# A change to a kernel

A Trainium2 kernel in raw Bass. Each change is traced through the code before it is run; then its result is given, and at the end why.

## The inputs

From the reference program:

~~~python
kernel_name = 'mk_seq_preln_d1_jaxref_r8_1d0f19'
_drawn_inputs = setup_inputs
def setup_inputs(seed: int=0):
    np.random.seed(seed)
    _w = jnp.asarray
    def _L0_attn_setup():
        import jax, jax.numpy as jnp
        import numpy as np
        B, T, D, H = (2, 256, 128, 16)
        DH = D // H
        ROPE_BASE = 10000.0
        def _rope(Xh, cos, sin):
            x0 = Xh[..., 0::2]
            x1 = Xh[..., 1::2]
            r0 = cos * x0 - sin * x1
            r1 = sin * x0 + cos * x1
            return jnp.stack((r0, r1), axis=-1).reshape(Xh.shape)
        key = jax.random.key(seed)
        ks = jax.random.split(key, 5)
        s = 1.0 / np.sqrt(D)
        return {'X': jax.random.normal(ks[0], (B, T, D), dtype=jnp.float32), 'W_q': jax.random.normal(ks[1], (D, D), dtype=jnp.float32) * s, 'W_k': jax.random.normal(ks[2], (D, D), dtype=jnp.float32) * s, 'W_v': jax.random.normal(ks[3], (D, D), dtype=jnp.float32) * s, 'W_o': jax.random.normal(ks[4], (D, D), dtype=jnp.float32) * s}
    _L0_attn_in = _L0_attn_setup()
    def _L0_ffn_setup():
        import jax, jax.numpy as jnp
        import numpy as np
        DIM = 128
        HIDDEN = 384
        SCALE = 1.0 / 127.0
        def _dequant(w_int, dtype):
            return w_int.astype(dtype) * jnp.asarray(SCALE, dtype)
        key = jax.random.key(seed)
        k_x, k_g, k_u, k_d = jax.random.split(key, 4)
        x = jax.random.normal(k_x, (4, 256, DIM), dtype=jnp.float32)
        w_gate = jax.random.randint(k_g, (HIDDEN, DIM), -127, 128, dtype=jnp.int32)
        w_up = jax.random.randint(k_u, (HIDDEN, DIM), -127, 128, dtype=jnp.int32)
        w_down = jax.random.randint(k_d, (DIM, HIDDEN), -127, 128, dtype=jnp.int32)
        return {'x': x, 'w_gate': w_gate, 'w_up': w_up, 'w_down': w_down}
    _L0_ffn_in = _L0_ffn_setup()
    _d = {'L0_attn_X': _L0_attn_in['X'], 'L0_attn_W_q': _L0_attn_in['W_q'], 'L0_attn_W_k': _L0_attn_in['W_k'], 'L0_attn_W_v': _L0_attn_in['W_v'], 'L0_attn_W_o': _L0_attn_in['W_o'], 'L0_ffn_w_gate': _L0_ffn_in['w_gate'], 'L0_ffn_w_up': _L0_ffn_in['w_up'], 'L0_ffn_w_down': _L0_ffn_in['w_down']}
    _x0 = _d['L0_attn_X']
    _d['L0_attn_X'] = jax.random.normal(jax.random.fold_in(jax.random.key(seed), 1), (4, 512, 128), dtype=_x0.dtype)
    del _x0
    return _d
def setup_inputs(seed=0):
    import zlib
    import numpy as np
    out = dict(_drawn_inputs(seed))
    spreads = {}
    factors = {}
    for name, (base, spread) in spreads.items():
        noise = np.random.default_rng([zlib.crc32(name.encode()), seed]).standard_normal(out[name].shape)
        drawn = base * np.exp(spread * noise) if base else spread * noise
        out[name] = jnp.asarray(drawn.astype(out[name].dtype))
    for name, factor in factors.items():
        out[name] = (out[name] * factor).astype(out[name].dtype)
    return out
~~~

## The kernel

This version passes the check below. Parts that the changes do not touch are left out, as marked.

~~~python
from contextlib import ExitStack
import concourse.bass as bass
from concourse import mybir
B, T, D = 4, 512, 128
H, DH = 16, 8
P = 128
NB = T // P
HID = 384
NC = HID // P
UH = 4
G = H // UH
EPS = 1e-5
SCALE = float(DH) ** -0.5
W_SCALE = 1.0 / 127.0
MASKED = -1e30
RUNS = [(3, 0), (2, 1), (1, 2)]
# ... lines 17 to 50 stand in the diff
              ["causal0", "causal1", "causal2", "k_sum", "k_rest", "root2", "max", "k_last"],
# ... lines 52 to 58 stand in the diff
    F32, BF16, I32 = mybir.dt.float32, mybir.dt.bfloat16, mybir.dt.int32
    ALU, ACT, AX = mybir.AluOpType, mybir.ActivationFunctionType, mybir.AxisListType
    x_v = X_d.rearrange("b (i p) d -> b p i d", p=P)
    out_v = out_d.rearrange("b (i p) d -> b p i d", p=P)
    q_scr = nc.dram_tensor("q_scr", [B, D, TERMS, T], BF16, kind="Internal").ap()
    k_scr = nc.dram_tensor("k_scr", [B, D, TERMS, T], BF16, kind="Internal").ap()
    ctx = ExitStack()
    with ctx:
        def sb(name, shape, dt=F32):
            return ctx.enter_context(nc.sbuf_tensor(name, shape, dt))
        def sem(name):
            return ctx.enter_context(nc.semaphore(name))
        def bank(name):
            return ctx.enter_context(nc.psum_tensor(name, [P, T], F32))
        x_sb = sb("x_sb", [P, B * NB, D])
# ... lines 74 to 85 stand in the diff
        power = sb("power", [P, B * NB])
        xn, xnT = sb("xn", [P, B * NB, D]), sb("xnT", [P, B, T])
# ... lines 88 to 102 stand in the diff
        x2, xn2, xn2T = sb("x2", [P, NB, D]), sb("xn2", [P, NB, D]), sb("xn2T", [P, T])
        th, gated = sb("th", [P, T]), sb("gated", [P, T])
        hT = sb("hT", [P, NC, T])
        nat_b = [bank(f"nat{n}") for n in range(NAT_BANKS)]
        st_b = [bank(f"st{n}") for n in range(ST_BANKS)]
        o_b = bank("o")
        m_b = [bank("misc0"), bank("misc1")]
        wo_b, x2t_b = (st_b[0], st_b[1]), (nat_b[2], o_b)
# ... lines 111 to 121 stand in the diff
        xt_done, proj_done = sem("xt_done"), sem("proj_done")
        v_done = sem("v_done")
        wo_done, x2t_done, gu_done, down_done = sem("wo_done"), sem("x2t_done"), sem("gu_done"), sem("down_done")
        picked = sem("picked")
        max_done, rot_done, const_done = sem("max_done"), sem("rot_done"), sem("const_done")
        ln1, ln2, xn_done, xn2_done = sem("ln1"), sem("ln2"), sem("xn_done"), sem("xn2_done")
        ot_done, denom_done, onat_done, oT_done = sem("ot_done"), sem("denom_done"), sem("onat_done"), sem("oT_done")
        x2_done = sem("x2_done")
        gated_done, h_done, y_done = sem("gated_done"), sem("h_done"), sem("y_done")
        dve_in = sem("dve_in")
# ... lines 132 to 188 stand in the diff
                pe.wait_ge(const_done, 1)
                pe.wait_ge(mp, n)
                pe.transpose(m_b[0][:, 0:P // 2].bitcast(BF16), m_pad[:, :], ident16[:, :]).then_inc(mt_done, 1)
            def four_T(out, src, done):
                for i in range(NB):
                    mm = pe.transpose(out[:, P * i:P * i + P], src(i), ident[:, :])
# ... lines 195 to 200 left out
            def project(b, n):
                pe.matmul(m_b[PROJ_BANK[n]][:, :], w_proj[:, n, :], xnT[:, b, :], start=True,
                          stop=True).then_inc(proj_done, 1)
# ... lines 204 to 212 stand in the diff
                for i in range(NB):
                    mm = pe.matmul(m_b[0][:, P * i:P * i + P], oT[:, P * i:P * i + P], w_proj[:, 5, :],
                                   start=True, stop=True)
                mm.then_inc(wo_done, 1)
            def xn2_T(b):
# ... lines 218 to 222 left out
            def down(b, i):
                if i == 0:
                    pe.wait_ge(h_done, NC * b + NC)
                for c in range(NC):
                    mm = pe.matmul(m_b[1][:, P * i:P * i + P], hT[:, c, P * i:P * i + P],
                                   w_ffn[:, 2, P * c:P * c + P], start=(c == 0), stop=(c == NC - 1))
                if i == NB - 1:
                    mm.then_inc(down_done, 1)
            def body(b, first, last):
                for g in range(G):
                    u = b * G + g
                    for p in range(POS):
# ... lines 235 to 244 stand in the diff
                        if p == MAX_AT:
                            if g == 0 and first:
                                pe.wait_ge(vc_done, 2)
                            if g == 0 and not first:
                                pe.wait_ge(vc_done, B)
# ... lines 250 to 311 left out
                        if turned_at(p):
                            back_, i = turned_at(p)
                            if not back_:
# ... lines 315 to 323 stand in the diff
            pe.wait_ge(clear_done, 3)
            keep_warm(0, nat_b[0])
# ... lines 326 to 331 left out
            pe.wait_ge(rot_done, 1)
            project(0, 2)
            pe.wait_ge(rot_done, 2)
            project(0, 3)
# ... lines 336 to 341 stand in the diff
                    mm = pe.matmul(pick_b[w][pair][:, :], pick[:, w, n, pair, :], parts[:, w, n, :],
                                   start=(n == 0), stop=(n == 2), skip_group_check=True)
# ... lines 344 to 356 stand in the diff
            values(1)
            body(0, True, False)
# ... lines 359 to 368 stand in the diff
                mm.then_inc(done, 1)
            for half in range(2):
                pe.wait_ge(oT_done, L + half + 1)
                for i in range(HB):
                    k = P * (HB * half + i)
                    mm = pe.matmul(wo_b[half][:, P * i:P * i + P], oT[:, k:k + P], w_proj[:, 5, :],
# ... lines 375 to 389 left out
            for half in range(2):
                pe.wait_ge(h_done, NC * (L + half + 1))
                for i in range(HB):
                    k = P * (HB * half + i)
                    for c in range(NC):
                        mm = pe.matmul(down_b[half][:, P * i:P * i + P], hT[:, c, k:k + P],
                                       w_ffn[:, 2, P * c:P * c + P], start=(c == 0), stop=(c == NC - 1))
                mm.then_inc(down_done, 1)
# ... lines 398 to 411 stand in the diff
                if step is not None:
                    last.then_inc(step, 1)
            def means(n, st, mv, step, tiles=NB):
# ... lines 415 to 417 left out
                for i in range(tiles):
                    last = dve.bn_aggr(mv(i), st(i))
# ... lines 420 to 461 left out
            def turn_back(k, n):
                dve.wait_ge(onat_done, n)
                dve.transpose(oT[:, 32 * k.start:32 * k.stop],
# ... lines 465 to 471 stand in the diff
                divide(t, ALL, 2 * b + t + 1)
            def add_x(b):
# ... lines 474 to 553 left out
            spread(lambda i: x_sb[:, NB + i, :], lambda i: stats[:, NB + i, :], None, HB)
            left(0)
# ... lines 556 to 565 stand in the diff
            with dve.Fori(1, B - 1) as b:
                body(b, False, False)
            body(B - 1, False, True)
            def half_of(t, half):
                return t[:, HT * half:HT * half + HT]
            def blocks(half):
# ... lines 572 to 578 stand in the diff
            invert(1, late, n + 1)
# ... lines 580 to 583 left out
            dve.wait_ge(stored, 16 * L)
# ... lines 585 to 608 left out
            for half in range(2):
                dve.wait_ge(down_done, L + half + 1)
                y = x2[:, blocks(half), :].rearrange("p i d -> p (i d)")
# ... lines 612 to 634 stand in the diff
                if n == 0 and not (isinstance(b, int) and b == 0):
                    act.wait_ge((scr_q, scr_k)[w], 16 * len(RUNS) * (b + 1))
                act.activation(parts[:, w, n, :], rest[:, w, :], ACT.Copy).then_inc(done, 1)
            def lay_values(b, first):
                act.wait_ge(vc_done, 1 if first else B)
# ... lines 640 to 650 stand in the diff
            def tanh(b, c):
                act.wait_ge(gu_done, 2 * (NC * b + c) + 1)
                act.activation(th[:, :], m_b[0][:, :], ACT.Tanh, scale=0.5).then_inc(tanh_done, 1)
            def body(b, first, last):
                for g in range(G):
                    u = b * G + g
                    for p in range(POS):
# ... lines 658 to 673 left out
                        if g >= 2 and first and p == ACT_AT["v"]:
                            v_copy(g)
# ... lines 676 to 687 stand in the diff
            heads_i = ident[:, 0:UH * DH].rearrange("p (a s i) -> p a s i", a=2, s=2)
            for t, both in enumerate(terms):
                for w in range(2):
# ... lines 691 to 698 stand in the diff
            act.wait_ge(c_in, 16)
            act.activation(mask16[:, :], mask, ACT.Copy).then_inc(const_done, 1)
# ... lines 701 to 713 stand in the diff
            body(0, True, False)
# ... lines 715 to 722 stand in the diff
            for half in range(2):
# ... lines 724 to 731 left out
        def _(pool):
            def wait(signal, n):
                if not isinstance(n, int):
                    n = pool.to_reg(n)
                    pool.wait_ge(clear_done, 1)
                pool.wait_ge(signal, n)
            def split_max(u, g):
                wait(max_done, NN * (u + 1))
                if not (isinstance(u, int) and u == 0):
                    wait(mt_done, u)
                pool.tensor_copy(m_parts[:, 0, :], m_row[:, g % 2, :]).then_inc(mp, 1)
                wait(mp, MP * u + 1)
                pool.tensor_tensor(m_rest[:, :], m_row[:, g % 2, :], m_parts[:, 0, :], ALU.subtract).then_inc(mp, 1)
                wait(mp, MP * u + 2)
                pool.tensor_copy(m_parts[:, 1, :], m_rest[:, :]).then_inc(mp, 1)
# ... lines 747 to 758 stand in the diff
                    wait(rot_done, 4 * b + 2 * w + 2)
                    if not (isinstance(b, int) and b == 0):
                        wait(done, n)
                    pool.tensor_tensor(q, rot[:, 2 * w, :], rot[:, 2 * w + 1, :], ALU.add).then_inc(done, 1)
# ... lines 763 to 798 left out
            def clear(t, value=0.0):
                pool.memset(t, value).then_inc(clear_done, 1)
            clear(power[:, :], -0.5)
# ... lines 802 to 820 stand in the diff
                wait(split[0], 2 * n + 2)
# ... lines 822 to 836 left out
        def _(sp):
            def store_run(b, w, run, rows=slice(0, D)):
                n, part = RUNS[run]
                t = sum(m for m, _ in RUNS[:run])
                src = (parts[rows, w, part:part + 1, :].broadcast_to([rows.stop - rows.start, n, T]) if w
                       else parts[rows, w, 0:n, :])
                sp.dma_start((q_scr, k_scr)[w][b, rows, t:t + n, :], src).then_inc((scr_q, scr_k)[w], 16)
            def scratch(b, w):
# ... lines 845 to 869 stand in the diff
                n = 16 * (b + 1) if isinstance(b, int) else sp.to_reg(16 * (b + 1))
                sp.wait_ge(c_in, 16)
# ... lines 872 to 890 stand in the diff
            sp.dma_start(ident[:, :], ident_d).then_inc(id_in, 16)
            sp.dma_start(w_proj[:, :, :], w_proj_d).then_inc(w_in, 16)
            sp.dma_start(const[:, :], const_d).then_inc(c_in, 16)
# ... lines 894 to 902 stand in the diff
                store_run(0, 1, 0, rows)
                sp.wait_ge(split[0], SPLIT)
                for run in range(len(RUNS)):
                    store_run(0, 0, run, rows)
                sp.wait_ge(split[1], 4)
# ... lines 908 to 917 stand in the diff
            body(B - 1, False, True)
            for half in range(2):
                k = slice(HB * half, HB * half + HB)
                sp.wait_ge(y_done, L + half + 1)
                sp.dma_start(out_v[L, :, k, :], x2[:, k, :]).then_inc(stored, 16)
            sp.wait_ge(stored, 16 * (L + 2))
def kernel(**inputs):
# ... lines 925 to 928 left out
    def turned(name, order=None):
        w = np.asarray(inputs[name])
# ... lines 931 to 938 stand in the diff
    angle = np.arange(T, dtype=np.float32)[None, :] * theta.astype(np.float32)[:, None]
    row = (np.arange(D) % DH) // 2
    sign = np.where(np.arange(D) % 2 == 0, -1.0, 1.0).astype(np.float32)[:, None]
    cos, sin = np.cos(angle)[row].astype(np.float32), (np.sin(angle)[row] * sign).astype(np.float32)
    arrays = {
        "x": np.ascontiguousarray(inputs["L0_attn_X"]),
# ... lines 945 to 951 stand in the diff
            for n, a in arrays.items()]
    args.append(nc.dram_tensor("out_0", (B, T, D), mb.dt.float32, kind="ExternalOutput").ap())
# ... lines 954 to 956 left out
~~~

## The check

Each version is built for the chip and then run in the instruction-level simulator with its race detector on. The run must end, and the outputs must be finite and agree with the reference within bounds. A version can fail by a data race, a semaphore race, a deadlock, NaN or inf, wrong values, a read of memory that it has not written, or a refusal by the build. The simulator fills memory that was never written with NaN and refuses most reads of bytes that still belong to an earlier tile. The race detector takes semaphore waits and drains, with what follows from them, as order. Queue order serves between TensorE's matmuls and transposes, except in the row-tile case below; on another engine it does not order a compute instruction's write after an earlier compute instruction's read, whatever the distance. It also counts as data races, when nothing orders them, two engines on one PSUM bank and 32-partition quadrant, reads included; two matmuls from different row tiles of one tiling mode into one bank and quadrant; and two Pool instructions in which different Q7 cores both read or both write the same 16 partitions, the cores being counted from each operand's start partition. A wait on an engine's compute instruction covers its earlier compute instructions. Most reads of SBUF or PSUM bytes last written under another tensor's name are refused, padding included.

## Change 1, to the kernel above

~~~diff
--- before.py
+++ after.py
@@ -17,34 +17,43 @@
 TERMS = sum(n for n, _ in RUNS)
 XR = TERMS * DH
 MR = 3
-NAT = [(3, a, 1) for a in range(4)] + [(2, a, 1) for a in range(4)] + [(1, 0, 2), (1, 2, 2), (0, 0, 4)]
-STS = ([[(a, 0, 0)] for a in range(4)] + [[(a, 1, 0), (a, 3, 384)] for a in range(4)]
-       + [[(2 * p, 2, 0), (2 * p + 1, 2, 256)] for p in range(2)])
+HP = H // 2
+GP = UH // 2
+Q = 64
+QB = T // Q
+NAT = ([[(j, a, 1)] for j in range(7, 3, -1) for a in range(GP)] + [[(3, 0, GP)], [(2, 0, GP)],
+       [(1, 0, GP), (0, 0, GP)]])
+STS = ([[(a, QB - kb, 0)] * (kb > 0) + [(a, kb, Q * kb)] for a in range(GP) for kb in range(4)]
+       + [[(0, 4, 0), (1, 4, T // 2)]])
 NN, NS = len(NAT), len(STS)
 def back(seq, k):
     return next(d for d in range(1, len(seq)) if seq[k - d] == seq[k])
 NAT_BANKS, ST_BANKS = 3, 2
 NAT_SEQ = [k % NAT_BANKS for k in range(G * NN)]
-ST_SEQ = [i % ST_BANKS for _ in range(G) for i in range(NS)]
+ST_SEQ = [k % ST_BANKS for k in range(G * NS)]
 PLACE = {(a, kb): (n, c) for n, pieces in enumerate(STS) for a, kb, c in pieces}
+SLOT = [0, 1, 2, 1]
 WARM = [14, 8]
 POS = 11
 HB, HT = NB // 2, T // 2
 SQ = T // 32
 PROJ_BANK = [1, 0, 1, 0]
 ST_AT = 7
-PV_AT = 8
-PV_ORDER = (0, 1, 3, 2)
+ST_STEP = (0, 1, 2, 4, 5, 6, 7, 9, 10)
+PV_AT = (8, 10)
+PV_RUNS = [(0, 1, 2), (3, 7, 6, 5, 4)]
 MAX_AT = 2
 def turned_at(p):
-    if p >= ST_AT:
-        return 0, p - ST_AT
-    return (1, p + POS - ST_AT) if p + POS - ST_AT < NS else None
-PE_AT = {"q": (0, 0), "q_swap": (0, 4), "k": (0, 6), "k_swap": (0, 10), "w_o": (1, 4), "xn2_T": (2, 2), "gate0":
+    for i in range(NS):
+        if ST_AT + ST_STEP[i] in (p, p + POS):
+            return (ST_AT + ST_STEP[i]) // POS, i
+    return None
+LATE = [i for i in range(NS) if ST_AT + ST_STEP[i] >= POS]
+PE_AT = {"q": (0, 0), "q_swap": (0, 4), "k": (0, 6), "k_swap": (0, 10), "w_o": (1, 5), "xn2_T": (2, 2), "gate0":
          (2, 4), "up0": (2, 6), "gate1": (2, 8), "up1": (2, 8), "gate2": (3, 0), "up2": (3, 1), "down0": (3, 4),
          "down1": (3, 5), "down2": (3, 5), "down3": (3, 8), "xn_T": 0, "v": 6}
-DVE_AT = {"q": (0, 0), "q_swap": (0, 5), "k": (0, 6), "turn1": (0, 8), "k_swap": (0, 10), "norm1": (0, 9),
-          "back": (1, 1), "add_x": (1, 5), "spread": (1, 6), "means": (1, 7), "centre0": (1, 10), "centre1": (1,
+DVE_AT = {"q": (0, 0), "q_swap": (0, 5), "k": (0, 6), "turn1": (1, 0), "k_swap": (0, 10), "norm1": (1, 1),
+          "back": (1, 3), "add_x": (1, 6), "spread": (1, 7), "means": (1, 8), "centre0": (1, 10), "centre1": (1,
           10), "gate0": (2, 5), "up0": (2, 5), "gate1": (2, 5), "up1": (2, 8), "turn0": (2, 10), "gate2": (3,
           0), "up2": (3, 1), "add_y": (3, 5), "norm0": (3, 7)}
 POOL_ORDER = [["causal0", "causal1", "causal2", "q_sum", "q_rest", "q_last", "max"],
@@ -52,7 +61,7 @@
               ["causal0", "causal1", "causal2", "max"],
               ["causal0", "causal1", "causal2", "max"]]
 STAGES = ["sum", "rest", "last"]
-ACT_AT = {"max": 2, "q0": (0, 8), "q1": (0, 10), "values": (0, 9), "k0": (1, 8), "k1": (1, 10), "xn2_T": (2, 2),
+ACT_AT = {"max": 2, "q0": (0, 8), "q1": (0, 10), "values": (1, 0), "k0": (1, 8), "k1": (1, 10), "xn2_T": (2, 2),
           "tanh0": (2, 4), "tanh1": (2, 6), "tanh2": (3, 0), "xn_T": 4, "v": 6}
 def layer_kernel(nc, X_d, w_proj_d, w_ffn_d, ident_d, const_d, out_d):
     PROJ_TURN = sorted(range(4), key=lambda n: PE_AT[("q", "q_swap", "k", "k_swap")[n]])
@@ -74,12 +83,13 @@
         w_proj = sb("w_proj", [P, 6, D])
         w_int = sb("w_int", [P, 3, HID], I32)
         w_ffn = sb("w_ffn", [P, 3, HID])
-        const = sb("const", [P, 2 * T + P])
-        cos, sin, mask = const[:, 0:T], const[:, T:2 * T], const[:, 2 * T:2 * T + P]
+        const = sb("const", [P, 2 * T + Q])
+        cos, sin, mask = const[:, 0:T], const[:, T:2 * T], const[:, 2 * T:2 * T + Q]
         ident, ident16 = sb("ident", [P, P]), sb("ident16", [P, P], BF16)
-        mask16 = sb("mask16", [P, P], BF16)
+        mask16 = sb("mask16", [P, Q], BF16)
         minus, zeros = sb("minus", [P, T], BF16), sb("zeros", [P, T], BF16)
-        qx, kx = sb("qx", [P, H, T], BF16), sb("kx", [P, H, T], BF16)
+        qx, kx = sb("qx", [P, HP, T], BF16), sb("kx", [P, HP, T], BF16)
+        qs, ks = sb("qs", [P, 2 * GP, QB, 2, Q], BF16), sb("ks", [P, 2 * GP, QB, 2, Q], BF16)
         stats, mean_var = sb("stats", [P, B * NB, 6]), sb("mean_var", [P, B * NB, 2])
         rstd = sb("rstd", [P, B * NB])
         stats2, mean_var2, rstd2 = sb("stats2", [P, NB, 6]), sb("mean_var2", [P, NB, 2]), sb("rstd2", [P, NB])
@@ -88,15 +98,15 @@
         rot = sb("rot", [P, 4, T])
         rest = sb("rest", [P, 2, T])
         parts = sb("parts", [P, 2, 3, T], BF16)
-        v_nat = sb("v_nat", [P, B, NB, D])
-        v_aug = sb("v_aug", [P, NB, H, 32])
+        v_nat = sb("v_nat", [P, B, QB, HP, DH])
+        v_aug = sb("v_aug", [P, QB, HP, 32])
         pick = sb("pick", [P, 2, 3, 2, P], BF16)
         m_row = sb("m_row", [P, 2, UH * NB])
         m_rest = sb("m_rest", [P, UH * NB])
         m_pad = sb("m_pad", [P, P], BF16)
         m_parts = m_pad[:, 0:3 * UH * NB].rearrange("p (c m) -> p c m", c=3)
         mT = sb("mT", [3 * UH * NB, P], BF16)
-        pT = sb("pT", [P, 2, NS, T])
+        pT = sb("pT", [P, 3, NS, T])
         o_tok, o_nat = sb("o_tok", [P, 2, SQ, 2, 2 * DH]), sb("o_nat", [P, SQ, 2, 2, DH])
         denom = sb("denom", [P, 2, SQ, 2])
         oT = sb("oT", [P, T])
@@ -111,11 +121,12 @@
         gu_b = [(m_b[1], m_b[0], nat_b[0]), (nat_b[1], st_b[0], st_b[1])]
         down_b = x2t_b
         L = B - 1
-        pick_b = [(st_b[0], st_b[1]), (nat_b[2], o_b)]
+        pick_b = [(o_b, m_b[1]), (st_b[0], st_b[1])]
         x0_in, x_in, w_in, wi_in = sem("x0_in"), sem("x_in"), sem("w_in"), sem("wi_in")
         c_in, id_in = sem("c_in"), sem("id_in")
         ones_in, scr_q, scr_k = sem("ones_in"), sem("scr_q"), sem("scr_k")
-        heads_in = [sem("heads0_in"), sem("heads8_in"), sem("heads12_in")]
+        q_in, k_in = [sem("q_in0"), sem("q_in1")], [sem("k_in0"), sem("k_in1")]
+        qs_in, ks_in = [sem("qs_in0"), sem("qs_in1")], [sem("ks_in0"), sem("ks_in1")]
         m_in = [sem("m_in0"), sem("m_in1")]
         stored = sem("stored")
         nat_done, st_done, pv_done, mt_done = sem("nat_done"), sem("st_done"), sem("pv_done"), sem("mt_done")
@@ -132,57 +143,69 @@
         act_in, pick_set = sem("act_in"), sem("pick_set")
         exp_done, mtc_done, xtc_done, vc_done = sem("exp_done"), sem("mtc_done"), sem("xtc_done"), sem("vc_done")
         x2tc_done, tanh_done = sem("x2tc_done"), sem("tanh_done")
-        qx_clear = sem("qx_clear")
+        qs_clear = sem("qs_clear")
         clear_done, mp, mask_done = sem("clear_done"), sem("mp"), sem("mask_done")
         split = [sem("split_q"), sem("split_k")]
         va_done, rs1_done, rs2_done = sem("va_done"), sem("rs1_done"), sem("rs2_done")
-        MASKS = 5
-        CLEARED = 9
+        MASKS = 6
+        CLEARED = 11
         MP, SPLIT = 4, 5
+        def loads(b, g):
+            return 2 * b + (0, 1, 1, 2)[g]
         block = ctx.enter_context(nc.Block())
         @block.tensor
         def _(pe):
             def nat_step(u, g, i):
-                j, a0, n = NAT[i]
-                w = P * (j + 1)
                 out = nat_b[NAT_SEQ[g * NN + i]]
                 ago = back(NAT_SEQ, g * NN + i)
                 if not (isinstance(u, int) and u * NN + i < ago):
                     pe.wait_ge(max_done, u * NN + i + 1 - ago)
-                o3 = out[:, 0:n * w].rearrange("p (a k) -> p a k", a=n)
-                pe.matmul(o3[:, :, P * j:w], ident16[:, :],
-                          mask16[:, :].unsqueeze(1).broadcast_to([P, n, P]) if n > 1 else mask16[:, :].unsqueeze(1),
-                          start=True, stop=False, skip_group_check=True)
-                for a in range(n):
-                    h = UH * g + a0 + a
-                    mm = pe.matmul(o3[:, a, :], qx[:, h, P * j:P * j + P], kx[:, h, 0:w],
-                                   start=False, stop=True, skip_group_check=True)
+                c, o3 = 0, []
+                for j, a0, n in NAT[i]:
+                    w = Q * (j + 1)
+                    o3.append(out[:, c:c + n * w].rearrange("p (a k) -> p a k", a=n))
+                    c += n * w
+                for m, (j, a0, n) in enumerate(NAT[i]):
+                    pe.matmul(o3[m][:, :, Q * j:Q * j + Q], ident16[:, :],
+                              mask16[:, :].unsqueeze(1).broadcast_to([P, n, Q]) if n > 1 else mask16[:, :].unsqueeze(1),
+                              start=(m == 0), stop=False, skip_group_check=True)
+                for m, (j, a0, n) in enumerate(NAT[i]):
+                    for a in range(n):
+                        mm = pe.matmul(o3[m][:, a, :],
+                                       qs[:, GP * (g % 2) + a0 + a, j, :, :].rearrange("p s r -> p (s r)"),
+                                       kx[:, GP * g + a0 + a, 0:Q * j + Q],
+                                       start=False, stop=True, skip_group_check=True)
                 mm.then_inc(nat_done, 1)
             def st_step(u, b, g, i):
                 if i == 0:
-                    pe.wait_ge(m_in[g % 2], 16 * (G // 2 * b + g // 2 + 1))
+                    first = isinstance(b, int) and b == 0
+                    if first and g == 0:
+                        pe.wait_ge(act_in, 9)
+                        pe.wait_ge(ones_in, 32)
+                    else:
+                        pe.wait_ge(ks_in[g % 2], 32 * loads(b, g))
+                    pe.wait_ge(m_in[g % 2], 32 * (G // 2 * b + g // 2 + 1))
                 ago = back(ST_SEQ, g * NS + i)
                 if not (isinstance(u, int) and u * NS + i < ago):
                     pe.wait_ge(exp_done, u * NS + i + 1 - ago)
                 for a, kb, c in STS[i]:
-                    h = UH * g + a
-                    mm = pe.matmul(st_b[ST_SEQ[g * NS + i]][:, c:c + T - P * kb], kx[:, h, P * kb:P * kb + P],
-                                   qx[:, h, P * kb:T], start=True, stop=True)
+                    mm = pe.matmul(st_b[ST_SEQ[g * NS + i]][:, c:c + T - Q * kb],
+                                   ks[:, GP * (g % 2) + a, kb, :, :].rearrange("p s r -> p (s r)"),
+                                   qx[:, GP * g + a, Q * kb:T], start=True, stop=True)
                 mm.then_inc(st_done, 1)
-            def pv_step(u, g, kb, b, first):
-                need = {0: 1, 1: 2, 3: 3, 2: 5}[kb]
-                pe.wait_ge(mask_done, u * MASKS + need)
-                if kb == 0 and g == 0:
+            def pv_step(b, t, kb):
+                need = 6 if kb == 4 else 4
+                pe.wait_ge(mask_done, MASKS * (G * b + 2 * t + 1) + need)
+                if kb == 0 and t == 0:
                     pe.wait_ge(va_done, b + 1)
-                if kb == 0 and g % 2 == 0 and not (first and g == 0):
-                    pe.wait_ge(ot_done, 2 * b + g // 2)
-                for a in range(UH):
-                    n, c = PLACE[a, kb]
-                    mm = pe.matmul(o_b[32 * a:32 * a + 32, P * kb:T], v_aug[:, kb, UH * g + a, :],
-                                   pT[:, g % 2, n, c:c + T - P * kb],
-                                   start=(g % 2 == 0 and kb == 0), stop=(g % 2 == 1 and kb == 2),
-                                   skip_group_check=True)
-                if kb == 2:
+                if kb == 0 and not (isinstance(b, int) and b == 0 and t == 0):
+                    pe.wait_ge(ot_done, 2 * b + t)
+                for a in range(2 * GP):
+                    n, c = PLACE[a % GP, kb]
+                    mm = pe.matmul(o_b[32 * a:32 * a + 32, Q * kb:T], v_aug[:, kb, 2 * GP * t + a, :],
+                                   pT[:, SLOT[2 * t + a // GP], n, c:c + T - Q * kb],
+                                   start=(kb == 0), stop=(kb == PV_RUNS[-1][-1]), skip_group_check=True)
+                if kb == PV_RUNS[-1][-1]:
                     mm.then_inc(pv_done, 1)
             def max_T(u):
                 n = MP * (u + 1) if isinstance(u, int) else pe.to_reg(MP * (u + 1))
@@ -204,9 +227,10 @@
             def values(b):
                 if b:
                     pe.wait_ge(vc_done, b)
-                for i in range(NB):
-                    mm = pe.matmul(m_b[0][:, P * i:P * i + P], xnT[:, b, P * i:P * i + P], w_proj[:, 4, :],
-                                   start=True, stop=True)
+                for kb in range(QB):
+                    for s in range(2):
+                        mm = pe.matmul(m_b[0][Q * s:Q * s + Q, Q * kb:Q * kb + Q], xnT[:, b, Q * kb:Q * kb + Q],
+                                       w_proj[:, 4, Q * s:Q * s + Q], start=True, stop=True)
                 mm.then_inc(v_done, 1)
             def w_o(b):
                 pe.wait_ge(oT_done, b + 1)
@@ -235,10 +259,9 @@
                         if not (last and g == G - 1):
                             ng = (g + 1) % G
                             nb_ = b + 1 if g == G - 1 else b
-                            if p == 0 and ng != 1:
-                                pe.wait_ge(heads_in[max(0, ng - 1)], 48 * nb_ + 32)
-                            if p == 0 and first and g == 0:
-                                pe.wait_ge(heads_in[0], 32)
+                            if p == 0:
+                                pe.wait_ge(k_in[ng % 2], 32 * loads(nb_, ng))
+                                pe.wait_ge(qs_in[ng % 2], 32 * loads(nb_, ng))
                             nat_step(u + 1, ng, p)
                         if first and g == 3 and p == 0:
                             pe.wait_ge(const_done, 3)
@@ -315,9 +338,10 @@
                                 st_step(u, b, g, i)
                             elif not (first and g == 0):
                                 st_step(u - 1, b, (g - 1) % G, i)
-                        if p == PV_AT and not (first and g == 0):
-                            for kb in PV_ORDER:
-                                pv_step(u - 1, (g - 1) % G, kb, b - 1 if g == 0 else b, first if g else False)
+                        for run in range(2):
+                            if p == PV_AT[run] and g % 2 == 0 and not (first and g == 0):
+                                for kb in PV_RUNS[run]:
+                                    pv_step(b if g else b - 1, 0 if g else 1, kb)
             def keep_warm(n, out):
                 for i in range(WARM[n]):
                     pe.matmul(out[:, :], minus[:, 0:P], minus[:, :], start=True, stop=True)
@@ -336,6 +360,7 @@
             pe.wait_ge(rot_done, 4)
             values(0)
             pe.wait_ge(pick_set, 1)
+            pe.wait_ge(rot_done, 4)
             for w, n in ((0, 0), (1, 0), (0, 1), (0, 2), (1, 1), (1, 2)):
                 pe.wait_ge(split[w], min(2 * n + 2, SPLIT))
                 for pair in range(2):
@@ -344,13 +369,13 @@
                 if n == 2:
                     mm.then_inc(picked, 1)
             pe.wait_ge(const_done, 2)
-            pe.wait_ge(ones_in, 32)
+            pe.wait_ge(act_in, 3)
             for i in range(NN):
-                a = NAT[i][1] + NAT[i][2] - 1
-                pe.wait_ge(act_in, a + 1 if a < 2 else a + 3)
-                pe.wait_ge(dve_in, min(a, 1) + 1)
+                if i == 1:
+                    pe.wait_ge(dve_in, 3)
                 nat_step(0, 0, i)
                 if i == 8:
+                    pe.wait_ge(act_in, 5)
                     xn_T(1)
             pe.wait_ge(xtc_done, 2)
             pe.wait_ge(vc_done, 1)
@@ -359,10 +384,11 @@
             with pe.Fori(1, B - 1) as b:
                 body(b, False, False)
             body(B - 1, False, True)
-            for i in range(POS - ST_AT, NS):
+            for i in LATE:
                 st_step(B * G - 1, L, G - 1, i)
-            for kb in PV_ORDER:
-                pv_step(B * G - 1, G - 1, kb, L, False)
+            for run in PV_RUNS:
+                for kb in run:
+                    pv_step(L, 1, kb)
             def turn_half(out, src, half, done):
                 for i in range(HB):
                     mm = pe.transpose(out[:, P * i:P * i + P], src(HB * half + i), ident[:, :])
@@ -398,14 +424,17 @@
         @block.vector
         def _(dve):
             def row_max(u, g, i):
-                j, a0, n = NAT[i]
-                w = P * (j + 1)
                 dve.wait_ge(nat_done, u * NN + i + 1)
                 if i == 0 and not (isinstance(u, int) and u < 2):
                     dve.wait_ge(mp, MP * (u - 1))
-                dve.reduce_max(m_row[:, g % 2, NB * a0 + j:NB * (a0 + n - 1) + j + 1:NB],
-                               nat_b[NAT_SEQ[g * NN + i]][:, 0:n * w].rearrange("p (a k) -> p a k", a=n),
-                               AX.X).then_inc(max_done, 1)
+                c = 0
+                for j, a0, n in NAT[i]:
+                    w = Q * (j + 1)
+                    last = dve.reduce_max(m_row[:, g % 2, QB * a0 + j:QB * (a0 + n - 1) + j + 1:QB],
+                                          nat_b[NAT_SEQ[g * NN + i]][:, c:c + n * w].rearrange("p (a k) -> p a k", a=n),
+                                          AX.X)
+                    c += n * w
+                last.then_inc(max_done, 1)
             def spread(src, st, step, tiles=NB):
                 for i in range(tiles):
                     last = dve.bn_stats(st(i), src(i))
@@ -465,7 +494,7 @@
                               o_nat[:, k, :, :, :].rearrange("p k t s e -> p (k t s e)")).then_inc(oT_done, 1)
             ALL = slice(0, SQ)
             def turn_pair(b, t):
-                dve.wait_ge(pv_done, G * b + 2 * t + 2)
+                dve.wait_ge(pv_done, 2 * b + t + 1)
                 turn(t, ALL)
             def normalise(b, t):
                 invert(t, ALL, 2 * b + t + 1)
@@ -556,10 +585,14 @@
             spread(lambda i: x_sb[:, NB + HB + i, :], lambda i: stats[:, NB + HB + i, :], ln1, HB)
             left(1)
             means1(NB, NB, 1)
+            def blocks_of(w, a, s):
+                return pick_b[w][a][Q * s:Q * s + XR, :].rearrange("p (j r) -> p j r", j=QB)
+            dve.wait_ge(qs_clear, 1)
+            dve.wait_ge(picked, 1)
+            for s in range(2):
+                dve.tensor_copy(qs[Q * s:Q * s + XR, 1, :, s, :], blocks_of(0, 1, s)).then_inc(dve_in, 1)
             dve.wait_ge(picked, 2)
-            dve.wait_ge(clear_done, 7)
-            for s in range(2):
-                dve.tensor_copy(kx[0:XR, s, :], pick_b[1][0][64 * s:64 * s + XR, :]).then_inc(dve_in, 1)
+            dve.tensor_copy(kx[:, 1, :], pick_b[1][1][:, :]).then_inc(dve_in, 1)
             for i in range(NN):
                 row_max(0, 0, i)
             body(0, True, False)
@@ -572,7 +605,7 @@
                 return slice(HB * half, HB * half + HB)
             early, late = slice(0, SQ // 2), slice(SQ // 2, SQ)
             n = 2 * L + 2
-            dve.wait_ge(pv_done, G * B)
+            dve.wait_ge(pv_done, 2 * B)
             turn(1, early)
             turn(1, late)
             invert(1, early, n)
@@ -612,23 +645,26 @@
                 dve.tensor_tensor(y, down_b[half][:, 0:HT], y, ALU.add).then_inc(y_done, 1)
         @block.scalar
         def _(act):
-            def exp_step(u, g, i):
+            def exp_step(u, b, g, i):
                 act.wait_ge(st_done, u * NS + i + 1)
-                if i == 0 and not (isinstance(u, int) and u < 2):
-                    act.wait_ge(pv_done, u - 1)
-                w = 512
-                act.activation(pT[:, g % 2, i, 0:w], st_b[ST_SEQ[g * NS + i]][:, 0:w], ACT.Exp, scale=SCALE).then_inc(exp_done, 1)
+                b0 = isinstance(b, int) and b == 0
+                if i == 0 and not (b0 and g < 3):
+                    act.wait_ge(pv_done, 2 * b + (-1, 0, 0, 1)[g])
+                if i == 0 and b0 and g == 2:
+                    act.wait_ge(const_done, 3)
+                act.activation(pT[:, SLOT[g], i, :], st_b[ST_SEQ[g * NS + i]][:, :], ACT.Exp,
+                               scale=SCALE).then_inc(exp_done, 1)
             def copy_out(dst, src, wait, n, done):
                 act.wait_ge(wait, n)
                 act.activation(dst, src, ACT.Copy).then_inc(done, 1)
             def max_rows(u, b, g):
                 if not (isinstance(u, int) and u == 0):
-                    act.wait_ge(m_in[(g - 1) % 2], 16 * (G // 2 * b + (g + 1) // 2))
+                    act.wait_ge(m_in[(g - 1) % 2], 32 * (G // 2 * b + (g + 1) // 2))
                 copy_out(mT[:, :], m_b[0][0:3 * UH * NB, 0:P // 2].bitcast(BF16), mt_done, u + 1, mtc_done)
             def xn_T(b):
                 copy_out(xnT[:, b, :], m_b[1][:, :], xt_done, b + 1, xtc_done)
             def v_copy(b):
-                copy_out(v_nat[:, b, :, :].rearrange("p i d -> p (i d)"), m_b[0][:, :], v_done, b + 1, vc_done)
+                copy_out(v_nat[:, b, :, :, :].rearrange("p k h e -> p (k h e)"), m_b[0][:, :], v_done, b + 1, vc_done)
             def cast(b, w, n):
                 done = split[w]
                 act.wait_ge(done, SPLIT * b + 2 * n + 1)
@@ -640,11 +676,12 @@
                 if first:
                     act.wait_ge(clear_done, CLEARED)
                 else:
-                    act.wait_ge(pv_done, G * b)
-                va = v_aug[:, :, :, :].rearrange("p k (t s a) e -> p (k t) s a e", t=2, s=2)
-                vn = v_nat[:, :, :, :].rearrange("p b k (t s a e) -> p b (k t) s a e", t=2, s=2, a=UH)
+                    act.wait_ge(pv_done, 2 * b)
+                va = v_aug[:, :, :, :].rearrange("p k h e -> p (k h) e")
+                vn = v_nat[:, :, :, :, :].rearrange("p b k h e -> p b (k h) e")
                 for s in range(2):
-                    last = act.activation(va[:, :, s, :, 16 * s:16 * s + DH], vn[:, b, :, s, :, :], ACT.Copy)
+                    rows = slice(Q * s, Q * s + Q)
+                    last = act.activation(va[rows, :, 16 * s:16 * s + DH], vn[rows, b, :, :], ACT.Copy)
                 last.then_inc(va_done, 1)
             def xn2_T(b):
                 copy_out(xn2T[:, :], m_b[1][:, :], x2t_done, b + 1, x2tc_done)
@@ -676,12 +713,13 @@
                         if turned_at(p):
                             back_, i = turned_at(p)
                             if not back_:
-                                exp_step(u, g, i)
+                                exp_step(u, b, g, i)
                             elif not (first and g == 0):
-                                exp_step(u - 1, (g - 1) % G, i)
+                                exp_step(u - 1, b, (g - 1) % G, i)
             act.wait_ge(clear_done, 2)
-            act.activation(qx[:, :, :].bitcast(F32), zeros[:, :].bitcast(F32).unsqueeze(1).broadcast_to([P, H, T // 2]),
-                           ACT.Copy).then_inc(qx_clear, 1)
+            act.activation(qs[:, :, :, :, :].rearrange("p (h m) j s r -> p (h m) (j s r)", m=1).bitcast(F32),
+                           zeros[:, :].bitcast(F32).unsqueeze(1).broadcast_to([P, 4 * GP, T // 2]),
+                           ACT.Copy).then_inc(qs_clear, 1)
             act.wait_ge(id_in, 16)
             act.wait_ge(clear_done, 4)
             terms = [(m, part) for n, part in RUNS for m in range(n)]
@@ -691,8 +729,11 @@
                     to = pick[:, w, both[w], :, :].rearrange("p a (s c) -> p a s c", s=2)
                     last = act.activation(to[:, :, :, DH * t:DH * t + DH], heads_i, ACT.Copy)
             last.then_inc(pick_set, 1)
-            def row_copy(w, a):
-                act.activation((qx, kx)[w][0:XR, a, :], pick_b[w][a // 2][64 * (a % 2):64 * (a % 2) + XR, :],
+            def moving(w, a):
+                act.activation((qx, kx)[w][:, a, :], pick_b[w][a][:, :], ACT.Copy).then_inc(act_in, 1)
+            def stationary(w, a, s):
+                act.activation((qs, ks)[w][Q * s:Q * s + XR, a, :, s, :],
+                               pick_b[w][a][Q * s:Q * s + XR, :].rearrange("p (j r) -> p j r", j=QB),
                                ACT.Copy).then_inc(act_in, 1)
             act.activation(ident16[:, :], ident[:, :], ACT.Copy).then_inc(const_done, 1)
             xn_T(0)
@@ -701,13 +742,18 @@
             for w in range(2):
                 for n in range(2):
                     cast(0, w, n)
-            act.wait_ge(qx_clear, 1)
+            act.wait_ge(qs_clear, 1)
             act.wait_ge(picked, 1)
-            for a in range(UH):
-                row_copy(0, a)
+            for s in range(2):
+                stationary(0, 0, s)
             act.wait_ge(picked, 2)
-            for a in range(2, UH):
-                row_copy(1, a)
+            moving(1, 0)
+            for a in range(GP):
+                moving(0, a)
+            act.wait_ge(clear_done, 8)
+            for a in range(GP):
+                for s in range(2):
+                    stationary(1, a, s)
             v_copy(0)
             xn_T(1)
             v_copy(1)
@@ -715,8 +761,8 @@
             with act.Fori(1, B - 1) as b:
                 body(b, False, False)
             body(B - 1, False, True)
-            for i in range(POS - ST_AT, NS):
-                exp_step(B * G - 1, G - 1, i)
+            for i in LATE:
+                exp_step(B * G - 1, L, G - 1, i)
             def half_of(t, half):
                 return t[:, HT * half:HT * half + HT]
             copy_out(half_of(xn2T, 0), x2t_b[0][:, 0:HT], x2t_done, L + 1, x2tc_done)
@@ -747,12 +793,20 @@
                 wait(mp, MP * u + 3)
                 pool.tensor_tensor(m_parts[:, 2, :], m_rest[:, :], m_parts[:, 1, :], ALU.subtract).then_inc(mp, 1)
             def causal(u, g, n):
-                lo, hi, cols, need = [(0, 4, [0], 4), (4, 8, [0, 384], 8), (8, 10, [0, 256], 10)][n]
-                wait(exp_done, NS * u + need)
-                for c in cols:
-                    v = pT[:, g % 2, lo:hi, c:c + P]
-                    pool.affine_select(out=v, in_=v, compare_op=ALU.is_ge, fill=0.0, base=0,
-                                       pattern=[[0, hi - lo], [1, P]], channel_multiplier=-1).then_inc(mask_done, 1)
+                slot = pT[:, SLOT[g], :, :]
+                if n < 2:
+                    flat = slot[:, 4 * n:4 * n + 5, :].rearrange("p n c -> p (n c)")[:, 0:4 * (T + Q)]
+                    views = [flat.rearrange("p (m r) -> p m r", m=4)[:, :, 0:Q], slot[:, 4 * n + 1:4 * n + 4, 0:Q]]
+                else:
+                    views = [slot[:, 8, :].rearrange("p (a c) -> p a c", a=2)[:, :, 0:Q]]
+                wait(exp_done, NS * u + (4, 8, 9)[n])
+                for s in range(2):
+                    for v in views:
+                        rows = v[Q * s:Q * s + Q]
+                        last = pool.affine_select(out=rows, in_=rows, compare_op=ALU.is_ge, fill=0.0, base=0,
+                                                  pattern=[[0, v.shape[1]], [1, Q]], channel_multiplier=-1)
+                    last.then_inc(mask_done, 1)
+                    wait(mask_done, MASKS * u + 2 * n + s + 1)
             def split_rot(b, w, stage):
                 q, p3, done, n = rest[:, w, :], parts[:, w], split[w], SPLIT * b
                 if stage == 0:
@@ -802,19 +856,18 @@
             clear(zeros[:, :])
             clear(minus[:, :], -1.0)
             clear(pick[:, :, :, :, :].rearrange("p w n a c -> p (w n a c)").bitcast(F32))
-            kf = kx[:, :, :].rearrange("p h t -> p (h t)").bitcast(F32)
             clear(m_pad[:, :].bitcast(F32))
-            clear(kf[:, 0:H * T // 4])
+            clear(kx[:, GP:HP, :].rearrange("p h t -> p (h t)").bitcast(F32))
+            clear(qx[:, GP:HP, :].rearrange("p h t -> p (h t)").bitcast(F32))
             pool.wait_ge(clear_done, 1)
             root(0, mean_var[:, 0:NB, 1], rstd[:, 0:NB], ln1, rs1_done)
             wait(xn_done, 1)
-            clear(kf[:, H * T // 4:H * T // 2])
+            clear(ks[:, :, :, :, :].rearrange("p h j s r -> p (h j s r)").bitcast(F32))
             clear(v_aug[:, :, :, :])
-            pool.wait_ge(clear_done, CLEARED - 1)
-            va = v_aug[:, :, :, :].rearrange("p k (t s a) e -> p (k t) s a e", t=2, s=2)
+            pool.wait_ge(clear_done, CLEARED - 2)
             for s in range(2):
-                last = pool.memset(va[:, :, s, :, 16 * s + DH:16 * s + DH + 1], 1.0)
-            last.then_inc(clear_done, 1)
+                clear(v_aug[Q * s:Q * s + Q, :, :, 16 * s + DH:16 * s + DH + 1], 1.0)
+                pool.wait_ge(clear_done, CLEARED - 1 + s)
             wait(rot_done, 2)
             pool.tensor_tensor(rest[:, 0, :], rot[:, 0, :], rot[:, 1, :], ALU.add).then_inc(split[0], 1)
             for n in range(2):
@@ -845,25 +898,31 @@
                 sp.wait_ge(split[w], SPLIT * (b + 1))
                 for run in range(len(RUNS)):
                     store_run(b, w, run)
-            LOADS = [(0, 8, 1), (8, 12, 2), (12, 16, 3)]
-            def load(b, t, w):
-                h0, h1, g = LOADS[t]
-                if isinstance(b, int) and b == 0:
-                    n = 16 * len(RUNS) * (min(t, 1) + 1)
-                    h0 = UH if t == 0 else h0
+            def load(u, b, g, w):
+                n = 16 * len(RUNS) * (1 if isinstance(b, int) and b == 0 and g == 1 else b + 2)
+                sp.wait_ge((scr_q, scr_k)[w], n)
+                h0 = UH * g
+                for s in range(2):
+                    sp.dma_start((qx, kx)[w][Q * s:Q * s + XR, GP * g:GP * g + GP, :],
+                                 (q_scr, k_scr)[w][b, DH * h0:DH * (h0 + UH)].rearrange(
+                                     "(h s i) t c -> s (i t) h c", s=2, i=DH)[s]
+                                 ).then_inc((q_in, k_in)[w][g % 2], 16)
+            def spread(u, b, g, w):
+                if w and not (isinstance(u, int) and u < 2):
+                    sp.wait_ge(st_done, NS * (u - 1))
                 else:
-                    n = 16 * len(RUNS) * (b + 2)
-                    if w == 0:
-                        sp.wait_ge(st_done, NS * (G * (b - 1) + g + 1))
-                        sp.dma_start(qx[XR:XR + MR, h0:h1, :], zeros[0:3 * (h1 - h0), :]).then_inc(heads_in[t], 16)
-                dst, scr, done = ((qx, q_scr, scr_q), (kx, k_scr, scr_k))[w]
-                sp.wait_ge(done, n)
-                sp.dma_start(dst[0:XR, h0:h1, :],
-                             scr[b, DH * h0:DH * h1].rearrange("(h i) t c -> (i t) h c", i=DH)
-                             ).then_inc(heads_in[t], 16)
+                    sp.wait_ge((q_in, k_in)[w][g % 2], 32 * loads(b, g))
+                for s in range(2):
+                    rows = slice(Q * s, Q * s + XR)
+                    sp.dma_start((qs, ks)[w][rows, GP * (g % 2):GP * (g % 2) + GP, :, s, :].rearrange(
+                                     "p h j r -> p (h j) r"),
+                                 (qx, kx)[w][rows, GP * g:GP * g + GP, :].rearrange("p h (j r) -> p (h j) r", r=Q)
+                                 ).then_inc((qs_in, ks_in)[w][g % 2], 16)
             def max_rows(u, g):
                 sp.wait_ge(mtc_done, u + 1)
-                sp.dma_start(qx[XR:XR + MR, UH * g:UH * g + UH, :], mT[:, :]).then_inc(m_in[g % 2], 16)
+                for s in range(2):
+                    sp.dma_start(qx[Q * s + XR:Q * s + XR + MR, GP * g:GP * g + GP, :],
+                                 mT[:, Q * s:Q * s + Q]).then_inc(m_in[g % 2], 16)
             def store(b):
                 sp.wait_ge(y_done, b + 1)
                 sp.dma_start(out_v[b], x2[:, :, :]).then_inc(stored, 16)
@@ -872,19 +931,22 @@
                 sp.wait_ge(stored, n)
             def body(b, first, last):
                 for g in range(G):
-                    max_rows(b * G + g, g)
-                    if g == 0 and not first:
-                        load(b, 2, 0)
-                        load(b, 2, 1)
+                    u = b * G + g
                     if g == 1 and not last:
                         scratch(b + 1, 0)
                     if g == 2 and not last:
                         scratch(b + 1, 1)
-                        load(b + 1, 0, 0)
-                        load(b + 1, 0, 1)
-                    if g == 3 and not last:
-                        load(b + 1, 1, 0)
-                        load(b + 1, 1, 1)
+                    nb, ng = (b, g + 2) if g < 2 else (b + 1, g - 2)
+                    two_on = g < 2 or not last
+                    if two_on:
+                        load(u + 2, nb, ng, 0)
+                    max_rows(u, g)
+                    if two_on:
+                        load(u + 2, nb, ng, 1)
+                    if not (first and g == 0) and not (last and g == 3):
+                        spread(u + 1, b if g < 3 else b + 1, (g + 1) % G, 1)
+                    if two_on:
+                        spread(u + 2, nb, ng, 0)
                     if g == 3 and not first:
                         store(b - 1)
             sp.dma_start(x_sb[:, 0:NB, :], x_v[0]).then_inc(x0_in, 16)
@@ -894,9 +956,10 @@
             sp.dma_start(x_sb[:, NB:B * NB, :].rearrange("p (b i) d -> p b i d", b=B - 1),
                          X_d[1:B].rearrange("b (i p) d -> p b i d", p=P)).then_inc(x_in, 16)
             sp.dma_start(w_int[:, :, :], w_ffn_d).then_inc(wi_in, 16)
-            sp.wait_ge(clear_done, 7)
-            sp.dma_start(kx[XR:XR + MR, 0:8, :], minus[0:24, :]).then_inc(ones_in, 16)
-            sp.dma_start(kx[XR:XR + MR, 8:16, :], minus[0:24, :]).then_inc(ones_in, 16)
+            sp.wait_ge(clear_done, 8)
+            for s in range(2):
+                sp.dma_start(ks[Q * s + XR:Q * s + XR + MR, :, :, s, :].rearrange("p h j r -> p (h j) r"),
+                             minus[0:6 * GP, :]).then_inc(ones_in, 16)
             for t in range(2):
                 rows = slice(32 + 32 * t, 64 + 64 * t)
                 sp.wait_ge(split[1], 2)
@@ -908,10 +971,13 @@
                 store_run(0, 1, 1, rows)
                 sp.wait_ge(split[1], SPLIT)
                 store_run(0, 1, 2, rows)
-                sp.wait_ge(qx_clear, 1)
-                for part in ((0,), (1, 2))[t]:
-                    load(0, part, 0)
-                    load(0, part, 1)
+                if t == 0:
+                    for w in range(2):
+                        load(1, 0, 1, w)
+                    sp.wait_ge(qs_clear, 1)
+                    for w in range(2):
+                        spread(1, 0, 1, w)
+            sp.wait_ge(act_in, 5)
             body(0, True, False)
             with sp.Fori(1, B - 1) as b:
                 body(b, False, False)
@@ -931,8 +997,9 @@
         return np.ascontiguousarray((w if order is None else w[order]).T)
     swap = np.arange(D) ^ 1
     q, k = "L0_attn_W_q", "L0_attn_W_k"
-    heads = np.arange(D).reshape(2, 2, UH, DH).transpose(2, 0, 1, 3).reshape(D)
-    proj = [turned(q), turned(q, swap), turned(k), turned(k, swap), turned("L0_attn_W_v"),
+    heads = np.arange(D).reshape(2, UH, 2, DH).transpose(1, 0, 2, 3).reshape(D)
+    firsts = np.arange(D).reshape(HP, 2, DH).transpose(1, 0, 2).reshape(D)
+    proj = [turned(q), turned(q, swap), turned(k), turned(k, swap), turned("L0_attn_W_v", firsts),
             turned("L0_attn_W_o")[heads]]
     down = turned("L0_ffn_w_down").reshape(NC, P, D).transpose(1, 0, 2).reshape(P, HID)
     theta = np.float32(10000.0) ** (np.float32(-2.0) * np.arange(DH // 2, dtype=np.float32) / np.float32(DH))
@@ -945,7 +1012,7 @@
         "w_proj": np.ascontiguousarray(np.stack(proj, axis=1)),
         "w_ffn": np.ascontiguousarray(np.stack([turned("L0_ffn_w_gate"), turned("L0_ffn_w_up"), down], axis=1)),
         "ident": np.eye(P, dtype=np.float32),
-        "const": np.concatenate([cos, sin, np.triu(np.full((P, P), MASKED, np.float32), 1)], axis=1),
+        "const": np.concatenate([cos, sin, np.tile(np.triu(np.full((Q, Q), MASKED, np.float32), 1), (2, 1))], axis=1),
     }
     nc = bacc.Bacc("TRN2", target_bir_lowering=False, num_devices=1)
     args = [nc.dram_tensor(f"in_{n}", a.shape, mb.dt.from_np(a.dtype), kind="ExternalInput").ap()
~~~

### Trace

1. Hunks in order.
- Constants: heads go in pairs (HP=8, GP=2, Q=64, QB=8). NAT, STS, ST_STEP, PV_RUNS, SLOT and the AT tables are new.
- Buffers: `const` and `mask16` narrow; `qx`/`kx` halve; `qs`/`ks` are new; `v_nat` and `v_aug` are regrouped; `pT` gains a third slot.
- PSUM and semaphores: `pick_b` moves to `[(o_b, m_b[1]), (st_b[0], st_b[1])]`. `q_in`, `k_in`, `qs_in`, `ks_in` and `qs_clear` are new; MASKS=6, CLEARED=11.
- TensorE: nat, st and pv steps, `values`, the head-load waits, the prologue waits and the tail.
- Vector: `row_max`, the `pv_done` counts, the prologue copies from `pick_b`.
- Scalar: `exp_step`, `lay_values`, the clear of `qs`, `moving`/`stationary`.
- Pool: `causal`, the clears. Sync: `load`, `spread`, `max_rows`, the prologue. Host: head orders and the mask.

2. Schedule tables. NAT has 4·2+2+1 = 11 entries, so NN = 11 = POS. STS has 8+1 = 9, so NS = 9. ST_AT+ST_STEP gives 7,8,9,11,12,13,14,16,17; `turned_at` yields i=0..2 at p=7..9, i=3..6 at p=0..3 of the next unit and i=7,8 at p=5,6. LATE is 3..8, nine in all. G·NS = 36 is even, so the two score banks keep alternating over batches. Widths: j=7 takes 512 columns, (3,0,2) takes 2·256 = 512, the last entry 256+128 = 384. All fit one bank.

3. Is the pair packing algebraically right? `qs` is block diagonal: rows 64s..64s+47, column block s. `ident16` with `mask16` adds the tiled triangle to both 64-row halves. In nat_step only m=0 has start=True, and the later masks of that bank land on cleared bits and overwrite. `ks` is block diagonal too, with -1 in rows 64s+48..50 and the maxima in the same rows of `qx`. Rows 48..50 of `qs` stay zero, so nat ignores the maxima. The products agree with the layout.

4. Values and heads. `firsts` orders columns (s,h,e), so m_b[0][64s+r, 64kb+8h+e] is head 2h+s of key 64kb+r, and `v_nat` reads it as (k h e). The two M=64 writes use different column tiles on disjoint quadrants. `o_b` row 32a+16s+e holds head 2(4t+a)+s, and the host's `transpose(1, 0, 2, 3)` gives (a,t,s,e), as the turn-back expects.

5. Clears counted: power 1, zeros 2, minus 3, pick 4, m_pad 5, kx 6, qx 7, ks 8, v_aug 9, ones 10 and 11. `act.wait_ge(clear_done, 8)` before `stationary(1, ...)` and `sp.wait_ge(clear_done, 8)` before the -1 rows both name `ks`. Pairs 0 and 1 of `qx` and `kx` get all 128 rows from `pick_b`, whose unused rows come from the cleared `pick`. No unwritten read appears here.

6. Space. `qx`,`kx`,`qs`,`ks` together equal the old 32 KiB. `pT` grows from 40960 to 55296 bytes. The printed buffers come to roughly 191 KiB; the Trainium skill's SBUF page leaves about 208 KiB. It fits.

7. Clear of `qs`: the output view is [P,4,1024] bf16, so [P,4,512] as F32, while the source is `broadcast_to([P, 4 * GP, T // 2])` = [P,8,256]. Each has 2048 elements per partition, but the shapes differ. Whether the builder insists on equal shapes for an activation is not shown, and the Trainium skill does not say. This is an open risk of a refusal, not a finding.

8. The prologue readers of `pick_b`. q pairs 0 and 1 now sit in o_b and m_b[1]; k pairs 0 and 1 in st_b[0] and st_b[1].
- Vector, after `dve.wait_ge(picked, 1)`: `blocks_of(0, 1, s)` reads m_b[1] at rows 0..47 and 64..111, incrementing `dve_in` to 1 and 2. After `picked` 2 it reads st_b[1] whole into `kx[:, 1, :]`, giving `dve_in` 3.
- Scalar, after `picked` 1: `stationary(0, 0, s)` reads o_b. After `picked` 2: `moving(1, 0)` reads st_b[0], `moving(0, 0)` reads o_b, `moving(0, 1)` reads m_b[1] on all 128 partitions. After `clear_done` 8, `stationary(1, 1, s)` reads st_b[1].

9. Are Vector and Scalar ordered on m_b[1] and st_b[1]? Scalar's waits here are `qs_clear`, `picked` and `clear_done`. None is raised by Vector. Could `picked` 2 carry the order? It comes from TensorE; between the two `picked` increments TensorE waits only on `split[1]`, raised by Vector and Scalar for the k parts, and Vector's last increment of it there, in `left(1)`, comes before its copies. `dve_in` is waited on by TensorE alone, at `if i == 1: pe.wait_ge(dve_in, 3)`, after both `picked` increments. Conversely, Vector waits for no `act_in` before its copies. Thus the m_b[1] reads are unordered between engines: quadrants 0 to 3 overlap.

10. st_b[1] repeats the fault: Vector's `kx[:, 1, :]` copy needs only `picked` 2, and Scalar's `stationary(1, 1, s)` needs `picked` 2 and `clear_done` 8, a Pool count. The Trainium skill's PSUM page counts two engines reading one bank and quadrant as a collision, ScalarE read with VectorE read included, and the stated check counts reads too. In the old code Vector read nat_b[2] alone and Scalar read st_b and o_b, so the banks were disjoint; the second reader of m_b[1] and of st_b[1] removed that.

11. Later overwrites of these banks. `xn_T(1)` writes m_b[1] after `act_in` 5 and `dve_in` 3, which cover both readers. `st_step` waits for `act_in` 9 at first, and `dve_in` 3 was already met, so st_b is free. The first pv waits on masks from exps that Scalar runs after its o_b reads.

12. pT and masks. Slots 0,1,2,1: g=3 reuses slot 1 after `pv_done` 2b+1, i.e. pair t=0, which read it. `causal` n=0 selects 576m for m=0..3, hence the diagonal blocks at slot m, column 64m, and slots 1..3 at column 0. Six increments per unit match MASKS. The need of 4 for kb other than 4 covers slots 0..7, and 6 covers slot 8.

13. Loads. `load` takes rows (h s i) from DH·4g, matching pairs 2g and 2g+1; (i t) steps uniformly in DRAM. `loads(0,1)` = 1 agrees with the one prologue load and spread, 32 each. `max_rows` moves 48·64 = 3072 elements into 3·2·512, twice at 16, matching the 32-step waits.

14. Weighing. The two Vector/Scalar pairs on m_b[1] and st_b[1] have no ordering wait on any schedule, and they occur in the prologue before the first scores. The shape difference in step 7 could refuse the build first, but no rule supports that. The forecast is a data race, as PSUM bank conflicts between reads of m_b[1] and then st_b[1].

Verdict before the run: it fails with a data race (chance of passing: 10 in 100).

### Result

The version failed with a data race.

~~~text
PsumBankConflict: PSUM bank conflict (core 0): Activation READ(misc1) and the earlier DVE READ(misc1) both use PSUM bank 7, partitions 0-31, and nothing orders them: the earlier instruction is DVE instruction #28 and engine Activation is only synchronized with DVE instructions through #23.
Prior Instruction I-1744 : DVE TensorCopy wait:S[picked]>=1 out=[dt.bfloat16@qs_set+1024:[[4096, 48], [128, 8], [1, 64]]] in=[dt.float32@misc1_set:[[512, 48], [1, 512]]]  update:S[dve_in]++1
Current Instruction I-2465 : ACT Activation out=[dt.bfloat16@qx_set+512:[[4096, 128], [1, 512]]] in=[dt.float32@misc1_set:[[512, 128], [1, 512]], 0, 1, 0] func=ActivationFunctionType.Copy  update:S[act_in]++1
~~~

## Trying a fix

Steps 8 to 10 found this: DVE #28, I-1744, reads `misc1` (`m_b[1]`) and `moving(0, 1)`, I-2465, reads it unordered. One Activation wait for `dve_in` 3 before the `moving(0, a)` loop also covers step 10's `st_b[1]` pair; the new `pick_b` sharing remains.

~~~diff
--- before.py
+++ after.py
@@ -749,4 +749,5 @@
             act.wait_ge(picked, 2)
             moving(1, 0)
+            act.wait_ge(dve_in, 3)
             for a in range(GP):
                 moving(0, a)
~~~

Count 3 stands behind all three Vector copies, so both later Activation reads of `m_b[1]` and `st_b[1]` follow Vector's. Vector's copies wait for `qs_clear` and `picked`, both raised before this wait can block, so no cycle shows in the printed lines. The left-out Vector prologue could hold one. The main risk is a second fault in the rewritten loads, masks or schedule, of which recounting the printed waits shows none. Chance of passing: 77 in 100.

The patched version passed the check.

The run confirms that one wait for `dve_in` 3 orders both shared banks, and it did not test `m_b[1]` and `st_b[1]` apart; the patched version was not run on a chip. The patch cures the fault and keeps the change whole. It gives up some overlap: `moving(0, 0)` reads only `o_b`, which Vector does not read there, yet it too waits for Vector's last copy.

## Why change 1 failed

The stated check counts two engines' reads of one PSUM bank and quadrant as a conflict, and a common wait on the TensorE producer orders neither reader against the other. Before the change Vector read `nat_b[2]` while Scalar read `st_b` and `o_b`, so no wait between them was needed.

The Trainium skill's PSUM page measures ScalarE read against VectorE read as a collision with mostly wrong data, so a chip is harmed when the reads overlap.

The trace in hindsight. Steps 8 and 9 decided it: both readers of `m_b[1]` were listed and no Scalar wait there leads to Vector's copies. Step 10's `st_b[1]` pair is real by the code but not in the message; the patched version orders it with the same wait.

Step 2 is false in "LATE is 3..8, nine in all": that is six entries; nine is NS.

Step 14 is too broad in "before the first scores": it holds for the first `st_step`, which waits for `act_in` 9, but not for the first natural-layout scores. `nat_step(0, 0, 0)` needs only `act_in` 3, while `moving(0, 1)` is increment 5 and `stationary(1, 1, s)` are 8 and 9, so nothing puts them before it.

Step 7's doubt is settled: the unequal shapes were built and run.

To carry over. When PSUM tiles are reassigned so that two engines read the same bank and 32-partition quadrant, check that one engine waits, directly or through a chain, on the other's last read; a shared wait on the TensorE producer orders neither reader against the other.
